# A change to a kernel

A Trainium2 kernel in raw Bass. Each change is traced through the code before it is run; then its result is given, and at the end why.

## The inputs

From the reference program:

~~~python
kernel_name = 'mk_xattn_seq_d2_seqx_r4_68b0c5'
~~~

The reference program's inputs, by name, type and shape:

~~~text
x: float32 [32, 128, 1024]
ctx_4096: float32 [32, 128, 1024]
L0_xattn_wq_rgb: float32 [128, 128]
L0_xattn_wk_rgb: float32 [128, 128]
L0_xattn_wv_rgb: float32 [128, 128]
L0_xattn_wq_point: float32 [128, 128]
L0_xattn_wk_point: float32 [128, 128]
L0_xattn_wv_point: float32 [128, 128]
L0_xattn_proj_r2p: float32 [128, 128]
L0_xattn_proj_p2r: float32 [128, 128]
L1_xattn_Wq: float32 [128, 128]
L1_xattn_bq: float32 [128]
L1_xattn_Wk: float32 [128, 128]
L1_xattn_bk: float32 [128]
L1_xattn_Wv: float32 [128, 128]
L1_xattn_bv: float32 [128]
L1_xattn_Wo: float32 [128, 128]
L1_xattn_bo: float32 [128]
L1_xattn_gn_w: float32 [128]
L1_xattn_gn_b: float32 [128]
~~~

## The kernel

This version passes the check below. Parts that the changes do not touch are left out, as marked.

~~~python
import concourse.bass as bass
from concourse import mybir
from concourse.alu_op_type import AluOpType as ALU
from contextlib import ExitStack
B, C, N, H = 32, 128, 1024, 8
EPS = 1e-5
PAIRS = B // 2
CH = N // C
HC = CH // 2
HALF = N // 2
QUADS = 4
H64 = C // 2
W32 = 32
TB = 4
PIECES = 4
# ... lines 16 to 19 left out
def cross_attention_pair_kernel(nc, x, y, weights, vectors, quad_rows, consts, out):
# ... lines 21 to 24 left out
    with ctx:
        def sb(name, shape, dt=f32):
            return ctx.enter_context(nc.sbuf_tensor(name, shape, dt))
        def pb(name, shape):
            return ctx.enter_context(nc.psum_tensor(name, shape, f32))
        def sem(name):
            return ctx.enter_context(nc.semaphore(name))
# ... lines 32 to 37 left out
        ident = cst[:, 0:C]
# ... lines 39 to 41 left out
        zero_eps = cst[:, k0:k0 + 4]
# ... lines 43 to 50 left out
        raw = [sb(f"raw{n}", [C, 2, N]) for n in range(4)]
        y_blocks = [sb(f"y_blocks{n}", [C, QUADS, N // QUADS]) for n in range(4)]
# ... lines 53 to 58 left out
        sk = sb("sk", [C, 2, C])
        smax = sb("smax", [C, 6])
        ssum = sb("ssum", [C, 6])
        sinv = sb("sinv", [C, 6])
# ... lines 63 to 69 stand in the diff
        cshift = [sb(f"cshift{n}", [C, 2]) for n in range(2)]
        pq_hi = [sb(f"pq_hi{n}", [C, 2, 2, C], f32r) for n in range(2)]
# ... lines 72 to 81 stand in the diff
        nscale = sb("nscale", [C, 2])
        nbias = sb("nbias", [C, 2])
        res = [sb(f"res{n}", [C, N]) for n in range(4)]
        tpx = [pb(f"tpx{n}", [C, HC, C]) for n in range(2)]
        gacc = pb("gacc", [C, HALF])
        mid = pb("mid", [C, 2, HALF])
        mid0, mid1 = mid[:, 0, :], mid[:, 1, :]
        stat = pb("stat", [C, HALF])
# ... lines 90 to 98 stand in the diff
        y_in = [sem(f"y_in{n}") for n in range(4)]
        blocks_in = [sem(f"blocks_in{n}") for n in range(4)]
        x_half_in = [sem(f"x_half_in{n}") for n in range(2)]
        y_half_in = [sem(f"y_half_in{n}") for n in range(2)]
        stored = [sem(f"stored{n}") for n in range(4)]
        prepared = sem("prepared")
        attn_zero = sem("attn_zero")
# ... lines 106 to 112 stand in the diff
        gram_ready = sem("gram_ready")
        u12_done = sem("u12_done")
        u3_done = sem("u3_done")
        u12_ready = sem("u12_ready")
# ... lines 117 to 139 left out
        split_hi = sem("split_hi")
        split_lo = sem("split_lo")
        o_done = sem("o_done")
        o_out = sem("o_out")
# ... lines 144 to 153 stand in the diff
        norm_ready = sem("norm_ready")
        normed = sem("normed")
        last_normed = sem("last_normed")
        def steps(eng, step):
# ... lines 158 to 164 left out
        BOTH = slice(0, 2)
        block = ctx.enter_context(nc.Block())
        @block.sync
        def _(sp):
            def load_x(h, n):
                sp.dma_start(raw[n][:, 0, :], x[4 * h + n]).then_inc(x_in[n], 16)
            def load_y(h, n):
                sp.dma_start(raw[n][:, 1, :], y[4 * h + n]).then_inc(y_in[n], 16)
            def load_blocks(h, n):
                blocks = y[4 * h + n].rearrange("(i c) (a m) -> i a c m", c=W32, a=QUADS)
                for i in range(QUADS):
                    sp.dma_start(y_blocks[n][:, i, :], blocks[i]).then_inc(blocks_in[n], 16)
            sp.dma_start(cst[:, :], consts).then_inc(consts_in, 16)
            for i in range(2):
                cols = slice(HALF * i, HALF * (i + 1))
                sp.dma_start(raw[0][:, 0, cols], x[0][:, cols]).then_inc(x_half_in[i], 16)
                sp.dma_start(raw[0][:, 1, cols], y[0][:, cols]).then_inc(y_half_in[i], 16)
            load_x(0, 1)
            load_y(0, 1)
            sp.dma_start(vec[:, :], vectors).then_inc(weights_in, 16)
            sp.dma_start(quad[:, :, :], quad_rows).then_inc(weights_in, 16)
            sp.dma_start(wt[:, :, :], weights).then_inc(weights_in, 16)
# ... lines 187 to 198 stand in the diff
                sp.wait_ge(split_lo, 2 * n + 2)
# ... lines 200 to 215 stand in the diff
                    if b == 1:
                        sp.wait_ge(last_normed, 2)
# ... lines 218 to 229 stand in the diff
                step(i, 0, True, True, True)
                step(i, 1, True, True, True)
            last = PAIRS // 2 - 1
            step(last, 0, True, True, True, refill=False)
            step(last, 1, True, True, True, refill=False)
            step(last + 1, 0, False, True, True)
            step(last + 1, 1, False, False, True)
            for n in range(4):
                sp.wait_ge(stored[n], 16 * (B // 4 + 1))
        @block.tensor
        def _(pe):
# ... lines 241 to 246 stand in the diff
            pe.wait_ge(ones_set, TB)
            def x_transpose(h, u, b, i):
                slot = 2 * u + b
                n = 2 * (4 * h + slot) + i
                if i == 0:
                    pe.wait_ge(x_in[slot], 16 * (h + 1))
                pe.wait_ge(xt_ready, n - 1)
                chunks = raw[slot][:, 0, :].rearrange("c (r m) -> c m r", m=CH)
# ... lines 255 to 281 stand in the diff
                if begin == 0 and end == CH:
                    pe.wait_ge(xt_ready, 2 * n + 2)
                    pe.wait_ge(yt_ready, 2 * n + 2)
                elif begin % HC == 0:
                    pe.wait_ge(xt_ready, 2 * n + begin // HC + 1)
                    pe.wait_ge(yt_ready, 2 * n + begin // HC + 1)
                if begin == 0 and not (isinstance(n, int) and n < 1):
                    pe.wait_ge(gram_ready, n)
                for c in range(begin, end):
                    mm = pe.matmul(gacc[:, 0:2 * C + 1], t[slot][:, c, C:2 * C], t[slot][:, c, :],
                                   start=(c == 0), stop=(c == CH - 1))
                if end == CH:
                    mm.then_inc(gram_done, 1)
            def out_half(h, u, b, half, last=False):
                bank = o_last[b][half] if last else oacc[half]
                slot = 2 * u + b
# ... lines 298 to 305 left out
                cols = slice(half * HALF, (half + 1) * HALF)
# ... lines 307 to 312 left out
                for s in range(2):
                    mm = pe.matmul(bank[:, :], pq_lo[u][:, b, s, :], xy_hi[slot][:, s, cols],
                                   start=False, stop=(s == 1))
                mm.then_inc(o_done, 1)
            def group_moments(p, bs=BOTH):
                pe.wait_ge(mom_ready, p + 1 + bs.start)
                pe.matmul(stat_mb[:, :, bs], mean_w, mom[:, :, bs], start=True, stop=True).then_inc(stat_done, 1)
            def u_products(p):
# ... lines 321 to 327 left out
                for a in range(2):
                    dst = mid0[:, a * 2 * C:(a + 1) * 2 * C]
                    mm = pe.matmul(dst, gram[:, a, 0:C], wt[:, 0:2, :], start=True, stop=True)
                mm.then_inc(u12_done, 1)
                for a in range(2):
                    mm = pe.matmul(mid1[:, a * C:(a + 1) * C], gram[:, a, C:2 * C], w("kT"), start=True, stop=True)
                mm.then_inc(u3_done, 1)
            def scores(p):
# ... lines 336 to 351 left out
                for j in range(4):
                    q = slice(W32 * j, W32 * (j + 1))
                    s3 = mid0[q, 4 * W32:6 * W32]
                    mm = pe.matmul(s3, w("bq_rows")[:, q], sk[:, :, q], start=False, stop=True)
                mm.then_inc(scores_done, 1)
            def z_operands(p):
                pe.wait_ge(attn_ready, p + 1)
            def z_products(p):
                for s in range(3):
                    for r in range(2):
                        i, a, name = ((0, s, "vp"), (1, s, "vr"))[r] if s < 2 else (2, r, "oT")
                        for g in range(2):
                            k = g ^ r
                            rows, cols = slice(H64 * g, H64 * (g + 1)), slice(H64 * k, H64 * (k + 1))
                            mm = pe.matmul(mid[cols, g, s * C:(s + 1) * C], attn[rows, 2 * i + a, :], w(name)[rows, :],
                                           start=True, stop=True, tile_position=(H64 * g, H64 * k))
                mm.then_inc(z_done, 1)
            def m_products(p, last):
# ... lines 370 to 372 left out
                pe.matmul(mid1[:, 0:2 * C], w("ppT"), z[:, 0, 0:2, :], start=True, stop=True)
                pe.matmul(mid1[:, 2 * C:4 * C], w_rot[:, 0, :], z[:, 1, 0:2, :], start=True, stop=True).then_inc(m12_done, 1)
                pe.matmul(mid0[:, 0:C], w("v"), z[:, 0, 2, :], start=True, stop=True)
                pe.matmul(mid0[:, C:2 * C], w_rot[:, 1, :], z[:, 1, 2, :], start=True, stop=True).then_inc(m3_done, 1)
                pe.wait_ge(abv_ready, p + 1)
                pe.matmul(mid0[:, 2 * C:2 * C + 2], w("oT"), abv[:, :], start=True, stop=True)\
                    .then_inc(wo_abv_done, 1)
            def pq_products(p):
                pe.wait_ge(n_ready, p + 1)
                for a in range(2):
                    for s in range(2):
                        k = 2 * a + s
                        mm = pe.matmul(mid1[:, k * C:(k + 1) * C], nmat[:, 1 - s, a, :], nmat[:, 2, a, :],
                                       start=True, stop=True)
                mm.then_inc(pq_done, 1)
# ... lines 388 to 445 stand in the diff
                    out_half(h - 1, u, 1, 1, True)
                    group_moments(p - 2, slice(1, 2))
            steps(pe, step)
        @block.scalar
        def _(act):
            def xt_out(h, u, b, i):
                slot = 2 * u + b
                n = 4 * h + slot
                act.wait_ge(x_transposed, 2 * n + i + 1)
                if i == 0 and not (isinstance(n, int) and n < TB):
                    act.wait_ge(gram_done, n - TB + 1)
                act.activation(t[slot][:, HC * i:HC * (i + 1), 0:C], tpx[i][:, :, :], ACT.Copy)\
                    .then_inc(xt_ready, 1)
            def keys_times_sums(p):
                if isinstance(p, int) and p < 1:
# ... lines 461 to 464 left out
                for a in range(2):
                    last = act.activation(sk[:, a, :], w("kT"), ACT.Copy, scale=gram[:, a, 2 * C:2 * C + 1])
                last.then_inc(sk_ready, 1)
            def norm_scale(p):
# ... lines 469 to 476 left out
            def u12_out(p):
                act.wait_ge(u12_done, p + 1)
                act.activation(u12[:, :, :, :], mid0[:, :], ACT.Copy).then_inc(u12_ready, 1)
            def exponent(p):
                act.wait_ge(shifted, p + 1)
                act.activation(probs[:, :, :], sc[:, :, :], ACT.Exp).then_inc(exp_ready, 1)
            def z_out_last(p):
                act.wait_ge(z_done, p + 1)
                bank = mid[:, 0, 0:3 * C].rearrange("p (s c) -> p s c", c=C)
                act.activation(z[0:H64, 0, :, :], bank[0:H64, :, :], ACT.Copy)
                act.activation(z[H64:C, 1, :, :], bank[H64:C, :, :], ACT.Copy).then_inc(z_ready, 1)
            def z_out(p):
                act.wait_ge(z_done, p + 1)
                act.activation(z[0:H64, :, :, :], mid[0:H64, :, 0:3 * C].rearrange("p r (s c) -> p r s c", c=C), ACT.Copy)
                act.activation(z[H64:C, :, :, :], mid[H64:C, ::-1, 0:3 * C].rearrange("p r (s c) -> p r s c", c=C),
                               ACT.Copy).then_inc(z_ready, 1)
            def pq_high(p, parity):
                act.wait_ge(pq_done, p + 1)
                act.activation(pq_hi[parity][:, :, :, :], mid1[:, :], ACT.Copy).then_inc(pqhi_ready, 1)
            def gram_out(p, b):
                n = 2 * p + b
                act.wait_ge(gram_done, n + 1)
                if b == 0 and not (isinstance(p, int) and p < 1):
                    act.wait_ge(u3_done, p)
                    act.wait_ge(u3_ready, p)
                    act.wait_ge(sk_ready, p)
                act.activation(gram[:, b, :], gacc[:, 0:2 * C + 1], ACT.Copy).then_inc(gram_ready, 1)
            def split_high(h, u, b, s, back):
                slot = 2 * u + b
# ... lines 506 to 513 left out
            def out_to_sbuf(h, u, b, half):
                n = 4 * h + 2 * u + b
                act.wait_ge(o_done, 2 * n + half + 1)
                if half == 0:
                    act.wait_ge(stored[2 * u + b], 16 * (h + 1))
                act.activation(res[2 * u + b][:, half * HALF:(half + 1) * HALF], oacc[half][:, :], ACT.Copy)\
                    .then_inc(o_out, 1)
            def normalise_last(h, u, b, halves):
                act.wait_ge(norm_ready, 2 * h + u + 2 + b)
                act.wait_ge(stored[2 * u + b], 16 * (h + 1))
                for half in halves:
                    last = act.activation(res[2 * u + b][:, half * HALF:(half + 1) * HALF], o_last[b][half][:, :],
                                          ACT.Identity, bias=nbias[:, b:b + 1], scale=nscale[:, b:b + 1])
                last.then_inc(normed, 1)
            def normalise(h, u, b):
# ... lines 529 to 534 stand in the diff
                    xt_out(h, u, 0, 0)
                    xt_out(h, u, 0, 1)
                    split_high(h, u, 0, 0, back)
                    xt_out(h, u, 1, 0)
                    split_high(h, u, 0, 1, back)
# ... lines 540 to 602 stand in the diff
        @block.vector
        def _(dve):
            dve.memset(warm[:, :], 0.0).then_inc(warm_set, 1)
            dve.memset(attn[:, :, :], 0.0).then_inc(attn_zero, 1)
# ... lines 607 to 609 left out
            dve.memset(gate[:, 2:3], 0.0).then_inc(normed, 2)
            dve.memset(gate[:, 8:9], 0.0).then_inc(x_in[0], 16)
            dve.memset(gate[:, 9:10], 0.0).then_inc(y_in[0], 16)
            dve.memset(gate[:, 7:8], 0.0).then_inc(norm_ready, 1)
            for n in range(4):
                dve.memset(gate[:, 3 + n:4 + n], 0.0).then_inc(stored[n], 16)
            dve.wait_ge(attn_zero, 1)
            def prepare():
# ... lines 618 to 620 left out
                dve.tensor_scalar(w("qpT"), w("qpT"), s0, None, ALU.mult).then_inc(prepared, 1)
                dve.tensor_scalar(w("qrT"), w("qrT"), s0, None, ALU.mult).then_inc(prepared, 1)
                dve.tensor_scalar(w("qT"), w("qT"), s1, None, ALU.mult).then_inc(prepared, 1)
                dve.tensor_scalar(w("bq_rows"), w("bq_rows"), s1, None, ALU.mult).then_inc(prepared, 1)
                dve.tensor_scalar(nbq[:, :], col("bq"), s1 * N, None, ALU.mult).then_inc(prepared, 1)
                dve.tensor_copy(mask6[:, 0:4, :], other_head.unsqueeze(1).broadcast_to([C, 4, W32]))
                dve.wait_ge(prepared, 5)
                for a in range(2):
                    last = dve.scalar_tensor_tensor(out=mask6[:, 4 + a, :], in0=bk32, scalar=nbq[:, :],
# ... lines 630 to 644 stand in the diff
                dst = t[slot][:, HC * i:HC * (i + 1), C:2 * C].rearrange("p m (i c) -> p m i c", c=W32)
                dve.transpose(dst, blocks[:, HC * i:HC * (i + 1)]).then_inc(yt_ready, 1)
            def pq_low(p, parity):
                dve.wait_ge(pqhi_ready, p + 1)
                dve.tensor_tensor(pq_lo[parity][:, :, :, :].rearrange("p a s c -> p (a s c)"), mid1[:, :],
                                  pq_hi[parity][:, :, :, :].rearrange("p a s c -> p (a s c)").bitcast(f32),
                                  ALU.subtract).then_inc(pqlo_ready, 1)
            def half_stats(h, u, b, half):
                n = 4 * h + 2 * u + b
                dve.wait_ge(o_out, 2 * n + half + 3)
                dve.bn_stats(hstat[:, b, half, :], res[2 * u + b][:, half * HALF:(half + 1) * HALF])\
                    .then_inc(hstat_ready, 1)
# ... lines 657 to 659 left out
            def half_moments(p, bs=BOTH):
                dve.wait_ge(hstat_ready, 4 * p + 2 * bs.stop)
                dve.memset(gate[:, 0:1], 0.0)
                for b in range(bs.start, bs.stop):
                    dve.bn_aggr(pstat[:, b, :], hstat[:, b, :, :]).then_inc(pstat_ready, 1)
            def partition_moments(p, u, bs=BOTH):
# ... lines 666 to 694 stand in the diff
                    dve.wait_ge(normed, 2 * p + 1)
                    dve.wait_ge(last_normed, 1)
                dve.tensor_scalar(nscale[:, b:b + 1], rstd[:, b:b + 1], col("gn_w"), None, ALU.mult)\
                    .then_inc(nscale_ready, 1)
                dve.wait_ge(nscale_ready, p + 1 + b)
                dve.scalar_tensor_tensor(out=nbias[:, b:b + 1], in0=cmu[:, b:b + 1], scalar=nscale[:, b:b + 1],
                                         in1=col("gn_b"), op0=ALU.mult, op1=ALU.add).then_inc(norm_ready, 1)
            def z_out_last(p):
                dve.wait_ge(z_done, p + 1)
                bank = mid[:, 1, 0:3 * C].rearrange("p (s c) -> p s c", c=C)
                dve.tensor_copy(z[0:H64, 1, :, :], bank[0:H64, :, :])
                dve.tensor_copy(z[H64:C, 0, :, :], bank[H64:C, :, :]).then_inc(z_bank1_ready, 1)
            def normalise_last(h, u, b, half):
                dve.wait_ge(norm_ready, 2 * h + u + 2 + b)
                dve.wait_ge(stored[2 * u + b], 16 * (h + 1))
                dve.tensor_scalar(res[2 * u + b][:, half * HALF:(half + 1) * HALF], o_last[b][half][:, :],
                                  nscale[:, b:b + 1], nbias[:, b:b + 1], ALU.mult, ALU.add).then_inc(last_normed, 1)
            def normalise(h, u, b):
                dve.wait_ge(norm_ready, 2 * h + u + 2)
                dve.tensor_scalar(res[2 * u + b][:, :], res[2 * u + b][:, :], nscale[:, b:b + 1], nbias[:, b:b + 1],
                                  ALU.mult, ALU.add).then_inc(last_normed, 1)
            def u3_out(p):
                dve.wait_ge(u3_done, p + 1)
                for a in range(2):
                    last = dve.scalar_tensor_tensor(out=u3[:, a, :], in0=w("bk_rows"),
                                                    scalar=gram[:, a, 2 * C:2 * C + 1],
                                                    in1=mid1[:, a * C:(a + 1) * C], op0=ALU.mult, op1=ALU.add)
                last.then_inc(u3_ready, 1)
            def shift_scores(p):
                dve.wait_ge(scores_done, p + 1)
                dve.tensor_tensor(sc[:, :, :], sc[:, :, :], mask6[:, :, :], ALU.add).then_inc(masked, 1)
                dve.wait_ge(masked, p + 1)
                dve.tensor_reduce(smax[:, :], sc[:, :, :], AX.X, ALU.max).then_inc(max_ready, 1)
                dve.wait_ge(max_ready, p + 1)
                dve.tensor_tensor(sc[:, :, :], sc[:, :, :], smax[:, :].unsqueeze(2).broadcast_to([C, 6, W32]),
                                  ALU.subtract).then_inc(shifted, 1)
            def softmax_out(p):
# ... lines 732 to 742 left out
                for j in range(QUADS):
                    q = slice(W32 * j, W32 * (j + 1))
                    half = slice(W32 * (j % 2), W32 * (j % 2 + 1))
                    last = dve.tensor_tensor(attn[q, :, half], probs[q, :, :],
# ... lines 747 to 750 left out
            def n12_out(p):
                dve.wait_ge(m12_done, p + 1)
                dve.tensor_tensor(nmat[:, 0:2, :, :].rearrange("p i a c -> p (i a) c"),
                                  mid1[:, :].rearrange("p (i c) -> p i c", c=C),
                                  ident.unsqueeze(1).broadcast_to([C, 4, C]), ALU.add)
            def n3_out(p):
                dve.wait_ge(m3_done, p + 1)
                dve.wait_ge(wo_abv_done, p + 1)
                dve.tensor_tensor(nmat[:, 2, :, :], mid0[:, 0:2 * C].rearrange("p (i c) -> p i c", c=C),
                                  ident.unsqueeze(1).broadcast_to([C, 2, C]), ALU.add).then_inc(n_ready, 1)
            def c_out(p, parity):
                dve.wait_ge(wo_abv_done, p + 1)
                dve.tensor_scalar(cshift[parity][:, :], mid0[:, 2 * C:2 * C + 2], col("bo"), None, ALU.add)\
                    .then_inc(c_ready, 1)
            def step(h, u, front, middle, back):
                p = 2 * h + u
# ... lines 767 to 829 stand in the diff
        @block.gpsimd
        def _(pool):
            pool.wait_ge(consts_in, 16)
            def split_low(h, u, b, s):
                slot = 2 * u + b
                pool.wait_ge(split_hi, 2 * (4 * h + slot) + s + 1)
                for c in range(PIECES):
                    cols = slice(c * N // PIECES, (c + 1) * N // PIECES)
                    piece = pool.tensor_tensor(xy_lo[slot][:, s, cols], raw[slot][:, s, cols],
                                               xy_hi[slot][:, s, cols].bitcast(f32), ALU.subtract)
                piece.then_inc(split_lo, 1)
            def deviation(p, bs=BOTH):
                pool.wait_ge(var_ready, p + 1 + bs.start)
                pool.tensor_tensor(rstd[:, bs], var[:, bs], neg_half[:, bs], ALU.pow).then_inc(rstd_ready, 1)
# ... lines 844 to 889 left out
~~~

## The check

Each version is built for the chip and then run in the instruction-level simulator with its race detector on. The run must end, and the outputs must be finite and agree with the reference within bounds. A version can fail by a data race, a semaphore race, a deadlock, NaN or inf, wrong values, a read of memory that it has not written, or a refusal by the build. The simulator fills memory that was never written with NaN and refuses most reads of bytes that still belong to an earlier tile. The race detector takes semaphore waits and drains, with what follows from them, as order. Queue order serves between TensorE's matmuls and transposes, except in the row-tile case below; on another engine it does not order a compute instruction's write after an earlier compute instruction's read, whatever the distance. It also counts as data races, when nothing orders them, two engines on one PSUM bank and 32-partition quadrant, reads included; two matmuls from different row tiles of one tiling mode into one bank and quadrant; and two Pool instructions in which different Q7 cores both read or both write the same 16 partitions, the cores being counted from each operand's start partition. A wait on an engine's compute instruction covers its earlier compute instructions. Most reads of SBUF or PSUM bytes last written under another tensor's name are refused, padding included.

## Change 1, to the kernel above

~~~diff
--- before.py
+++ after.py
@@ -63,7 +63,10 @@
         attn = sb("attn", [C, 6, H64])
         warm = sb("warm", [C, 4 * C])
         abv_m = sb("abv_m", [C, 2, W32])
-        abv_s = sb("abv_s", [C, 2])
+        square = sb("square", [C, 2])
+        gmean = sb("gmean", [C, 2])
+        gsquare = sb("gsquare", [C, 2])
+        gvar = sb("gvar", [C, 2])
         abv = sb("abv", [C, 2])
         z = sb("z", [C, 2, 3, C])
         nmat = sb("nmat", [C, 3, 2, C])
@@ -72,10 +75,7 @@
         pq_lo = [sb(f"pq_lo{n}", [C, 2, 2, C], f32r) for n in range(2)]
         gate = sb("gate", [1, 10])
         hstat = sb("hstat", [C, 2, 2, 6])
-        pstat = sb("pstat", [C, 2, 2])
         mom = sb("mom", [C, 2, 2])
-        gmom = sb("gmom", [C, 2, 2])
-        neg_var = sb("neg_var", [C, 2])
         var = sb("var", [C, 2])
         rstd = sb("rstd", [C, 2])
         cmu = sb("cmu", [C, 2])
@@ -90,9 +90,11 @@
         sc = mid0[:, 0:6 * W32].rearrange("p (i c) -> p i c", c=W32)
         probs = mid0[:, 6 * W32:12 * W32].rearrange("p (i c) -> p i c", c=W32)
         stat_mb = stat[:, 0:4].rearrange("p (m b) -> p m b", b=2)
+        pstat = stat[:, 8:12].rearrange("p (b m) -> p b m", m=2)
+        mean_s, abv_s = stat[:, 16:18], stat[:, 32:34]
         oacc = [pb(f"oacc{n}", [C, HALF]) for n in range(2)]
         o_last = [oacc, [gacc, mid1]]
-        y_first = [oacc, [mid0, mid1]]
+        y_early = [oacc, [mid0, mid1], oacc, oacc]
         consts_in = sem("consts_in")
         weights_in = sem("weights_in")
         x_in = [sem(f"x_in{n}") for n in range(4)]
@@ -106,7 +108,7 @@
         warm_set = sem("warm_set")
         ones_set = sem("ones_set")
         x_transposed = sem("x_transposed")
-        y_first_done = sem("y_first_done")
+        y_early_done = sem("y_early_done")
         xt_ready = sem("xt_ready")
         yt_ready = sem("yt_ready")
         gram_done = sem("gram_done")
@@ -144,10 +146,12 @@
         hstat_ready = sem("hstat_ready")
         pstat_ready = sem("pstat_ready")
         mean_ready = sem("mean_ready")
+        square_ready = sem("square_ready")
         mom_ready = sem("mom_ready")
         stat_done = sem("stat_done")
-        gmom_ready = sem("gmom_ready")
-        neg_var_ready = sem("neg_var_ready")
+        gmean_ready = sem("gmean_ready")
+        gsquare_ready = sem("gsquare_ready")
+        gvar_ready = sem("gvar_ready")
         var_ready = sem("var_ready")
         rstd_ready = sem("rstd_ready")
         nscale_ready = sem("nscale_ready")
@@ -187,12 +191,11 @@
             k = WNAMES.index("prT")
             sp.dma_start(w_rot[0:H64, :, :], weights[H64:C, k:k + 2, :]).then_inc(weights_in, 16)
             sp.dma_start(w_rot[H64:C, :, :], weights[0:H64, k:k + 2, :]).then_inc(weights_in, 16)
-            load_x(0, 2)
-            load_blocks(0, 2)
-            load_x(0, 3)
-            load_blocks(0, 3)
-            load_y(0, 2)
-            load_y(0, 3)
+            for n in range(2, 4):
+                load_x(0, n)
+                load_y(0, n)
+            for n in range(2):
+                load_blocks(1, n)
             def refill_slot(h, u, b, first):
                 n = 4 * h + 2 * u + b
                 sp.wait_ge(split_hi, 2 * n + 2)
@@ -200,16 +203,17 @@
                 sp.wait_ge(x_transposed, 2 * n + 2)
                 load_x(h + 1, 2 * u + b)
                 if first:
-                    sp.wait_ge(y_first_done, 2 * b + 2)
+                    sp.wait_ge(y_early_done, 2 * n + 2)
+                    load_y(h + 1, 2 * u + b)
+                    if u == 1:
+                        load_blocks(h + 1, 2 * u + b)
                 else:
                     sp.wait_ge(yt_ready, 2 * n + 2)
-                load_blocks(h + 1, 2 * u + b)
-                load_y(h + 1, 2 * u + b)
-            def store(h, u, b, front, middle):
+                    load_blocks(h + 1, 2 * u + b)
+                    load_y(h + 1, 2 * u + b)
+            def store(h, u, b, middle):
                 q = 4 * h + 2 * u + b - 4
-                if front:
-                    sp.wait_ge(normed, q + 3)
-                elif middle:
+                if middle:
                     sp.wait_ge((normed, last_normed)[b], (q + 3, 1)[b])
                 else:
                     sp.wait_ge(normed, q + 2)
@@ -218,12 +222,11 @@
                 sp.dma_start(out[q], res[2 * u + b][:, :]).then_inc(stored[2 * u + b], 16)
             def step(h, u, front, middle, back, refill=True):
                 if front and refill:
-                    refill_slot(h, u, 0, not middle)
-                if back:
-                    store(h, u, 0, front, middle)
-                    store(h, u, 1, front, middle)
-                if front and refill:
-                    refill_slot(h, u, 1, not middle)
+                    for b in range(2):
+                        refill_slot(h, u, b, isinstance(h, int) and h == 0)
+                if back and not front:
+                    store(h, u, 0, middle)
+                    store(h, u, 1, middle)
             step(0, 0, True, False, False)
             step(0, 1, True, True, False)
             with sp.Fori(1, PAIRS // 2 - 1) as i:
@@ -241,6 +244,9 @@
             def warm_up():
                 for k in range(WARM):
                     pe.matmul(oacc[0][:, 0:3 * C], warm[:, 0:C], warm[:, C:4 * C], start=True, stop=True)
+            def keep_warm(count):
+                for k in range(count):
+                    pe.matmul(tpx[0][:, 0, :], warm[:, 0:C], warm[:, C:2 * C], start=True, stop=True)
             pe.wait_ge(warm_set, 1)
             warm_up()
             pe.wait_ge(consts_in, 16)
@@ -255,27 +261,29 @@
                 for c in range(HC):
                     mm = pe.transpose(tpx[i][:, c, :], chunks[:, HC * i + c], ident)
                 mm.then_inc(x_transposed, 1)
-            def x_transpose_first(b, i):
-                if b == 0:
+            def x_transpose_early(n, i):
+                if n == 0:
                     pe.wait_ge(x_half_in[i], 16)
-                else:
-                    if i == 0:
-                        pe.wait_ge(x_in[1], 16)
-                    pe.wait_ge(xt_ready, i + 1)
+                elif i == 0:
+                    pe.wait_ge(x_in[n], 16)
+                if n > 0:
+                    pe.wait_ge(xt_ready, 2 * n - 1 + i)
                 for c in range(HC):
                     cols = slice((HC * i + c) * C, (HC * i + c + 1) * C)
-                    mm = pe.transpose(tpx[i][:, c, :], raw[b][:, 0, cols], ident)
+                    mm = pe.transpose(tpx[i][:, c, :], raw[n][:, 0, cols], ident)
                 mm.then_inc(x_transposed, 1)
-            def y_transpose_first(b, i):
-                if b == 0:
+            def y_transpose_early(n, i):
+                if n == 0:
                     pe.wait_ge(y_half_in[i], 16)
                 elif i == 0:
-                    pe.wait_ge(y_in[1], 16)
-                bank = y_first[b][i][:, :].rearrange("p (c r) -> p c r", r=C)
+                    pe.wait_ge(y_in[n], 16)
+                if n > 1:
+                    pe.wait_ge(yt_ready, (1, 5)[n - 2] + i)
+                bank = y_early[n][i][:, :].rearrange("p (c r) -> p c r", r=C)
                 for c in range(HC):
                     cols = slice((HC * i + c) * C, (HC * i + c + 1) * C)
-                    mm = pe.transpose(bank[:, c, :], raw[b][:, 1, cols], ident)
-                mm.then_inc(y_first_done, 1)
+                    mm = pe.transpose(bank[:, c, :], raw[n][:, 1, cols], ident)
+                mm.then_inc(y_early_done, 1)
             def gram_chunks(h, u, b, begin, end):
                 slot = 2 * u + b
                 n = 4 * h + slot
@@ -388,58 +396,75 @@
             def step(h, u, front, middle, back):
                 p = 2 * h + u
                 if front and not middle:
-                    x_transpose_first(0, 0)
-                    y_transpose_first(0, 0)
-                    x_transpose_first(0, 1)
-                    y_transpose_first(0, 1)
+                    x_transpose_early(0, 0)
+                    y_transpose_early(0, 0)
+                    x_transpose_early(0, 1)
+                    y_transpose_early(0, 1)
                     gram_chunks(h, u, 0, 0, 4)
-                    x_transpose_first(1, 0)
-                    y_transpose_first(1, 0)
+                    x_transpose_early(1, 0)
+                    y_transpose_early(1, 0)
                     gram_chunks(h, u, 0, 4, 8)
-                    x_transpose_first(1, 1)
-                    y_transpose_first(1, 1)
+                    x_transpose_early(1, 1)
+                    y_transpose_early(1, 1)
                     gram_chunks(h, u, 1, 0, 8)
-                if front and middle:
+                elif front and not back:
+                    x_transpose_early(2, 0)
+                    x_transpose_early(2, 1)
+                    y_transpose_early(2, 0)
+                    y_transpose_early(2, 1)
+                    u_products(p - 1)
+                    gram_chunks(h, u, 0, 0, 4)
+                    scores(p - 1)
+                    gram_chunks(h, u, 0, 4, 8)
+                    x_transpose_early(3, 0)
+                    x_transpose_early(3, 1)
+                    y_transpose_early(3, 0)
+                    y_transpose_early(3, 1)
+                    z_operands(p - 1)
+                    z_products(p - 1)
+                    gram_chunks(h, u, 1, 0, 4)
+                    m_products(p - 1, False)
+                    gram_chunks(h, u, 1, 4, 6)
+                    pq_products(p - 1)
+                    gram_chunks(h, u, 1, 6, 8)
+                elif front:
                     x_transpose(h, u, 0, 0)
                     x_transpose(h, u, 0, 1)
-                if middle:
                     u_products(p - 1)
-                if back and (front or middle):
                     out_half(h - 1, u, 0, 0)
-                if back and front:
                     out_half(h - 1, u, 0, 1)
-                if middle:
                     scores(p - 1)
-                if back and middle and not front:
+                    out_half(h - 1, u, 1, 0)
+                    out_half(h - 1, u, 1, 1)
+                    x_transpose(h, u, 1, 0)
+                    gram_chunks(h, u, 0, 0, 3)
+                    z_operands(p - 1)
+                    gram_chunks(h, u, 0, 3, 4)
+                    z_products(p - 1)
+                    gram_chunks(h, u, 0, 4, 8)
+                    x_transpose(h, u, 1, 1)
+                    group_moments(p - 2)
+                    m_products(p - 1, False)
+                    gram_chunks(h, u, 1, 0, 4)
+                    pq_products(p - 1)
+                    gram_chunks(h, u, 1, 4, 8)
+                elif middle:
+                    u_products(p - 1)
+                    out_half(h - 1, u, 0, 0)
+                    scores(p - 1)
                     out_half(h - 1, u, 0, 1)
                     out_half(h - 1, u, 1, 0)
                     out_half(h - 1, u, 1, 1)
                     z_operands(p - 1)
-                if back and front:
-                    out_half(h - 1, u, 1, 0)
-                    out_half(h - 1, u, 1, 1)
-                if front and middle:
-                    x_transpose(h, u, 1, 0)
-                    gram_chunks(h, u, 0, 0, 3)
-                    z_operands(p - 1)
-                    gram_chunks(h, u, 0, 3, 4)
-                if middle:
                     z_products(p - 1)
-                if front and middle:
-                    gram_chunks(h, u, 0, 4, 8)
-                    x_transpose(h, u, 1, 1)
-                if middle:
-                    m_products(p - 1, not front)
-                if back and (front or middle):
-                    group_moments(p - 2)
-                if front and middle:
-                    gram_chunks(h, u, 1, 0, 4)
-                if middle:
+                    keep_warm(4)
+                    m_products(p - 1, True)
+                    keep_warm(2)
                     pq_products(p - 1)
-                if front and middle:
-                    gram_chunks(h, u, 1, 4, 8)
-                if back and not front and not middle:
+                    keep_warm(2)
+                else:
                     out_half(h - 1, u, 0, 0, True)
+                    group_moments(p - 3)
                     out_half(h - 1, u, 0, 1, True)
                     out_half(h - 1, u, 1, 0, True)
                     group_moments(p - 2, slice(0, 1))
@@ -529,6 +554,10 @@
                 act.wait_ge(norm_ready, 2 * h + u + 2)
                 act.activation(res[2 * u + b][:, :], res[2 * u + b][:, :], ACT.Identity,
                                bias=nbias[:, b:b + 1], scale=nscale[:, b:b + 1]).then_inc(normed, 1)
+            def store(h, u, b):
+                q = 4 * h + 2 * u + b - 4
+                act.wait_ge(normed, q + 3)
+                act.dma_start(out[q], res[2 * u + b][:, :]).then_inc(stored[2 * u + b], 16)
             def step(h, u, front, middle, back):
                 p = 2 * h + u
                 if front and not middle:
@@ -540,63 +569,62 @@
                     gram_out(p, 0)
                     xt_out(h, u, 1, 1)
                     split_high(h, u, 1, 0, back)
+                    split_high(h, u, 1, 1, back)
                     gram_out(p, 1)
                     keys_times_sums(p)
-                if middle:
+                elif front and not back:
+                    xt_out(h, u, 0, 0)
+                    xt_out(h, u, 0, 1)
                     u12_out(p - 1)
-                if front and middle:
+                    split_high(h, u, 0, 0, back)
+                    exponent(p - 1)
+                    gram_out(p, 0)
+                    xt_out(h, u, 1, 0)
+                    xt_out(h, u, 1, 1)
+                    z_out(p - 1)
+                    split_high(h, u, 0, 1, back)
+                    split_high(h, u, 1, 0, back)
+                    pq_high(p - 1, 1 - u)
+                    gram_out(p, 1)
+                    keys_times_sums(p)
+                    split_high(h, u, 1, 1, back)
+                elif front:
+                    u12_out(p - 1)
                     xt_out(h, u, 0, 0)
-                if back and (front or middle):
                     out_to_sbuf(h - 1, u, 0, 0)
-                if front and middle:
                     xt_out(h, u, 0, 1)
-                if front and middle and not back:
-                    split_high(h, 0, 1, 1, False)
-                if back and front:
                     out_to_sbuf(h - 1, u, 0, 1)
                     split_high(h, u, 0, 0, back)
-                if middle:
                     exponent(p - 1)
-                if back and middle and not front:
-                    out_to_sbuf(h - 1, u, 0, 1)
-                if back and middle:
                     out_to_sbuf(h - 1, u, 1, 0)
-                if back and front:
                     split_high(h, u, 0, 1, back)
-                if back and middle:
                     out_to_sbuf(h - 1, u, 1, 1)
-                if front and middle:
                     xt_out(h, u, 1, 0)
-                if back and front:
                     split_high(h, u, 1, 0, back)
-                if front and middle:
                     z_out(p - 1)
-                if middle and not front:
-                    z_out_last(p - 1)
-                if front and middle:
                     gram_out(p, 0)
                     xt_out(h, u, 1, 1)
-                if front and middle and not back:
-                    split_high(h, u, 0, 0, back)
-                if back and front:
                     split_high(h, u, 1, 1, back)
-                if middle:
-                    pq_high(p - 1, 1 - u)
-                if back and (front or middle):
                     norm_scale(p - 2)
                     normalise(h - 1, u, 0)
-                if front and middle and not back:
-                    split_high(h, u, 0, 1, back)
-                if front and middle:
+                    pq_high(p - 1, 1 - u)
+                    store(h, u, 0)
                     gram_out(p, 1)
-                if back and front:
                     normalise(h - 1, u, 1)
-                if front and middle:
                     keys_times_sums(p)
-                if front and middle and not back:
-                    split_high(h, u, 1, 0, back)
-                    split_high(h, u, 1, 1, back)
-                if back and not front and not middle:
+                    store(h, u, 1)
+                elif middle:
+                    u12_out(p - 1)
+                    out_to_sbuf(h - 1, u, 0, 0)
+                    exponent(p - 1)
+                    out_to_sbuf(h - 1, u, 0, 1)
+                    out_to_sbuf(h - 1, u, 1, 0)
+                    out_to_sbuf(h - 1, u, 1, 1)
+                    z_out_last(p - 1)
+                    pq_high(p - 1, 1 - u)
+                    norm_scale(p - 2)
+                    normalise(h - 1, u, 0)
+                else:
                     normalise_last(h - 1, u, 0, range(2))
                     normalise_last(h - 1, u, 1, range(1))
             steps(act, step)
@@ -630,15 +658,15 @@
                                                     in1=other_head, op0=ALU.mult, op1=ALU.add)
                 last.then_inc(prepared, 1)
                 dve.wait_ge(prepared, 6)
-            def y_first_out(b, i):
-                dve.wait_ge(y_first_done, 2 * b + i + 1)
-                dve.tensor_copy(t[b][:, HC * i:HC * (i + 1), C:2 * C],
-                                y_first[b][i][:, :].rearrange("p (c r) -> p c r", r=C)).then_inc(yt_ready, 1)
+            def y_early_out(n, i):
+                dve.wait_ge(y_early_done, 2 * n + i + 1)
+                dve.tensor_copy(t[n][:, HC * i:HC * (i + 1), C:2 * C],
+                                y_early[n][i][:, :].rearrange("p (c r) -> p c r", r=C)).then_inc(yt_ready, 1)
             def y_transpose(h, u, b, i):
                 slot = 2 * u + b
                 n = 4 * h + slot
                 if i == 0:
-                    dve.wait_ge(blocks_in[slot], 16 * QUADS * (h if u == 0 else h + 1))
+                    dve.wait_ge(blocks_in[slot], 16 * QUADS * h)
                     if not (isinstance(n, int) and n < TB):
                         dve.wait_ge(gram_done, n - TB + 1)
                 blocks = y_blocks[slot][:, :, :].rearrange("p i (c m) -> p m i c", c=W32)
@@ -666,29 +694,25 @@
                 count = p + 1 + bs.start
                 dve.wait_ge(pstat_ready, 2 * p + bs.stop)
                 dve.wait_ge(c_ready, p + 1)
+                dve.tensor_tensor(mean_s[:, bs], pstat[:, bs, 0], cshift[u][:, bs], ALU.add)
                 dve.tensor_tensor(mom[:, 0, bs], pstat[:, bs, 0], cshift[u][:, bs], ALU.add).then_inc(mean_ready, 1)
                 dve.wait_ge(mean_ready, count)
-                for b in range(bs.start, bs.stop):
-                    mean = mom[:, 0, b:b + 1]
-                    last = dve.scalar_tensor_tensor(out=mom[:, 1, b:b + 1], in0=mean, scalar=mean, in1=pstat[:, b, 1:2],
-                                                    op0=ALU.mult, op1=ALU.add)
-                last.then_inc(mom_ready, 1)
-            def moments_out(p, bs=BOTH):
-                dve.wait_ge(stat_done, p + 1 + bs.start)
-                dve.tensor_tensor(gmom[:, :, bs], stat_mb[:, :, bs], zero_eps.rearrange("p (m b) -> p m b", b=2)[:, :, bs],
-                                  ALU.add).then_inc(gmom_ready, 1)
-            def neg_variance(p, u, bs=BOTH):
-                dve.wait_ge(gmom_ready, p + 1 + bs.start)
-                for b in range(bs.start, bs.stop):
-                    mean = gmom[:, 0, b:b + 1]
-                    last = dve.scalar_tensor_tensor(out=neg_var[:, b:b + 1], in0=mean, scalar=mean,
-                                                    in1=gmom[:, 1, b:b + 1], op0=ALU.mult, op1=ALU.subtract)
-                last.then_inc(neg_var_ready, 1)
-                dve.wait_ge(norm_ready, p + 1 + bs.start)
-                dve.tensor_tensor(cmu[:, bs], cshift[u][:, bs], gmom[:, 0, bs], ALU.subtract)
-            def variance(p, bs=BOTH):
-                dve.wait_ge(neg_var_ready, p + 1 + bs.start)
-                dve.tensor_scalar(var[:, bs], neg_var[:, bs], -1.0, EPS, ALU.mult, ALU.max).then_inc(var_ready, 1)
+                dve.tensor_tensor(square[:, bs], mean_s[:, bs], mom[:, 0, bs], ALU.mult).then_inc(square_ready, 1)
+                dve.wait_ge(square_ready, count)
+                dve.tensor_tensor(mom[:, 1, bs], pstat[:, bs, 1], square[:, bs], ALU.add).then_inc(mom_ready, 1)
+            def variance(p, u, bs=BOTH):
+                count = p + 1 + bs.start
+                dve.wait_ge(stat_done, count)
+                dve.tensor_copy(gmean[:, bs], stat_mb[:, 0, bs]).then_inc(gmean_ready, 1)
+                dve.wait_ge(gmean_ready, count)
+                dve.tensor_tensor(gsquare[:, bs], stat_mb[:, 0, bs], gmean[:, bs], ALU.mult).then_inc(gsquare_ready, 1)
+                dve.wait_ge(gsquare_ready, count)
+                dve.scalar_tensor_tensor(out=gvar[:, bs], in0=stat_mb[:, 1, bs], scalar=EPS, in1=gsquare[:, bs],
+                                         op0=ALU.add, op1=ALU.subtract).then_inc(gvar_ready, 1)
+                dve.wait_ge(gvar_ready, count)
+                dve.wait_ge(norm_ready, count)
+                dve.tensor_scalar(var[:, bs], gvar[:, bs], EPS, None, ALU.max).then_inc(var_ready, 1)
+                dve.tensor_tensor(cmu[:, bs], cshift[u][:, bs], stat_mb[:, 0, bs], ALU.subtract)
             def norm_scale_last(p, b):
                 dve.wait_ge(rstd_ready, p + 1 + b)
                 if b == 0:
@@ -767,63 +791,68 @@
                 if front and not middle:
                     for b in range(2):
                         for i in range(2):
-                            y_first_out(b, i)
+                            y_early_out(b, i)
                     prepare()
-                if front and middle:
+                elif front and not back:
+                    y_early_out(2, 0)
+                    y_early_out(2, 1)
+                    u3_out(p - 1)
+                    shift_scores(p - 1)
+                    softmax_out(p - 1)
+                    y_early_out(3, 0)
+                    y_early_out(3, 1)
+                    n12_out(p - 1)
+                    n3_out(p - 1)
+                    c_out(p - 1, 1 - u)
+                    pq_low(p - 1, 1 - u)
+                elif front:
                     y_transpose(h, u, 0, 0)
-                if middle:
                     u3_out(p - 1)
-                if front and middle:
                     y_transpose(h, u, 0, 1)
-                if back and (front or middle):
                     half_stats(h - 1, u, 0, 0)
-                if middle:
                     shift_scores(p - 1)
-                if back and front:
                     half_stats(h - 1, u, 0, 1)
-                if middle:
                     softmax_out(p - 1)
-                if front and middle:
                     y_transpose(h, u, 1, 0)
-                if back and middle and not front:
-                    half_stats(h - 1, u, 0, 1)
-                if back and (front or middle):
                     half_stats(h - 1, u, 1, 0)
                     half_stats(h - 1, u, 1, 1)
                     half_moments(p - 2)
                     partition_moments(p - 2, u)
-                if front and middle:
                     y_transpose(h, u, 1, 1)
-                if middle and not front:
-                    z_out_last(p - 1)
-                if middle:
+                    variance(p - 2, u)
                     n12_out(p - 1)
                     n3_out(p - 1)
                     c_out(p - 1, 1 - u)
-                if back and (front or middle):
-                    moments_out(p - 2)
-                    neg_variance(p - 2, u)
-                    variance(p - 2)
-                if middle:
                     pq_low(p - 1, 1 - u)
-                if middle and not front:
-                    normalise(h - 1, u, 1)
-                if back and not front and not middle:
+                elif middle:
+                    u3_out(p - 1)
+                    half_stats(h - 1, u, 0, 0)
+                    shift_scores(p - 1)
+                    softmax_out(p - 1)
+                    half_stats(h - 1, u, 0, 1)
+                    z_out_last(p - 1)
+                    half_stats(h - 1, u, 1, 0)
+                    n12_out(p - 1)
+                    n3_out(p - 1)
+                    c_out(p - 1, 1 - u)
+                    half_stats(h - 1, u, 1, 1)
+                    pq_low(p - 1, 1 - u)
+                    half_moments(p - 2)
+                    partition_moments(p - 2, u)
+                    variance(p - 2, u)
+                else:
                     half_stats_last(h - 1, u, 0, 0)
                     half_stats_last(h - 1, u, 0, 1)
                     half_moments(p - 2, slice(0, 1))
                     partition_moments(p - 2, u, slice(0, 1))
+                    normalise(h - 1, 0, 1)
                     half_stats_last(h - 1, u, 1, 0)
-                    moments_out(p - 2, slice(0, 1))
-                    neg_variance(p - 2, u, slice(0, 1))
-                    variance(p - 2, slice(0, 1))
+                    variance(p - 2, u, slice(0, 1))
                     norm_scale_last(p - 2, 0)
                     half_stats_last(h - 1, u, 1, 1)
                     half_moments(p - 2, slice(1, 2))
                     partition_moments(p - 2, u, slice(1, 2))
-                    moments_out(p - 2, slice(1, 2))
-                    neg_variance(p - 2, u, slice(1, 2))
-                    variance(p - 2, slice(1, 2))
+                    variance(p - 2, u, slice(1, 2))
                     norm_scale_last(p - 2, 1)
                     normalise_last(h - 1, u, 1, 1)
             steps(dve, step)
~~~

### Trace

1. The diff, in order.
- SBUF: `abv_s`, `pstat`, `gmom`, `neg_var` go; `square`, `gmean`, `gsquare`, `gvar` come.
- PSUM bank `stat` gains `pstat` (columns 8:12), `mean_s` (16:18), `abv_s` (32:34).
- `y_first` becomes `y_early` with four entries; semaphores are renamed or added.
- SP: new load order, `refill_slot` branches on h == 0, and `store` moves partly to ACT.
- PE: `keep_warm`, early transposes for slots 0 to 3, reordered steps.
- ACT: reordered steps and `store`.
- DVE: `y_early_out`, a `blocks_in` count, new moment chain, one merged `variance`, reordered steps.

2. Blocks and y loads. Does each slot get block data before `y_transpose`? The wait is `16 * QUADS * h`, so 64 at h=1. Slots 0 and 1 get `load_blocks(1, n)` in the prologue; slots 2 and 3 get it in the h=0, u=1 refill. At h=1 the refill loads h=2, giving 128. Overwriting `y_blocks` waits `yt_ready` 2n+2. At h=0, overwriting raw y waits `y_early_done` 2n+2 and the split waits. Counts agree.

3. Early banks. Slot 2 uses `oacc[i]` after `yt_ready` 1+i, the copy of slot 0 half i. Slot 3 waits 5+i, the copy of slot 2 half i. `tpx[i]` for slot 2 waits `xt_ready` 3+i, exactly `xt_out` of slot 1 half i. Slot 1's `mid0`/`mid1` copies are numbers 3 and 4, and PE waits `yt_ready` 4 in gram(1) before `u_products`. Slot 3's `oacc` copies are 7 and 8, covered by gram(3). These close.

4. Progress in step(0,1). Do queues block each other? PE needs slot 2 copies, which DVE issues first and ACT issues first. `scores` needs `u12_out`, `u3_out`, both ahead. `exponent` needs `shifted`, issued after scores. `z_products` needs `softmax_out`, issued before `y_early_out(3, ...)`. No printed cycle.

5. `keep_warm` writes `tpx[0]` in step(8,0). The last ACT reader is `xt_out(7,1,1,0)`, and PE waited on its `xt_ready` in `gram_chunks` for n=31. Bank and operands are legal, and `warm` was set at the start.

6. Stores. ACT stores q=0..27 after `normed` q+3; q=27 needs 30, which is 2+28. SP stores q=28 at 31 and q=29 at `last_normed` 1. Each slot reaches 16 + 8*16 = 144, the final wait. `normalise(7,0,1)` on DVE now runs in step(8,1) and waits `norm_ready` 16, which follows `norm_scale(14)`. `norm_scale_last(15,0)` waits `last_normed` 1, issued earlier. It closes.

7. `stat` bank sharing. DVE writes `abv_s`, `pstat` and `mean_s`; PE writes `stat_mb`. `group_moments` waits `mom_ready`, and that increment is on the last DVE instruction of the chain, so it covers earlier ones. From there to `stat_done` DVE runs only `y_transpose` in the front step, which touches SBUF. In step(8,1) it runs `normalise` and `half_stats_last(...,1,0)`, which reads `gacc`. The users of `abv_s` in `softmax_out` are in left-out lines; the printed neighbours keep that function before `partition_moments` on the same queue.

8. Operand legality. The Trainium skill's PSUM page allows VectorE one PSUM tensor input and 4-byte writes. `mean_s` takes `pstat` and `cshift`; `square` takes `mean_s` and `mom`; `gsquare` takes `stat_mb` and `gmean`; `gvar` takes `stat_mb` and `gsquare`. One PSUM input each, fp32 throughout.

9. Reads after writes in the chain. `mean_s` is written before the `mean_ready` increment, so the wait covers it. `gmean`, `gsquare` and `gvar` each have their own wait. The value is m2 + EPS - mean², clamped at EPS, equal to the removed chain.

10. Tail counts. DVE `variance(14)` in step(8,0) waits `stat_done` 15. PE now gives it in step(8,1) through `group_moments(p - 3)`, p=17, after `out_half(7,1,0,0,True)`. That product needs `pq_low(15)`, which DVE issued before `variance(14)`. Then 15 b0 gives 16 and b1 gives 17. No cycle.

11. `cmu`. Who guards it now? The removed code wrote `cmu` in `neg_variance`, before `variance` with `.then_inc(var_ready, 1)`. Pool's `deviation` waits `var_ready` and increments `rstd_ready`, so that chain covered `cmu`. The new lines are `dve.tensor_scalar(var[:, bs], ...).then_inc(var_ready, 1)`, then `dve.tensor_tensor(cmu[:, bs], ...)` with no increment. The write now follows the signal, and a wait covers only earlier instructions.

12. First trip of step 11: h=1, u=0, p=2. DVE runs `variance(0, 0)`: `var_ready` 1, then `cmu`. Pool sees 1 and raises `rstd_ready`. ACT is at `norm_scale(0)`, which produces `nscale` and `nbias`; the `nbias` formula in `norm_scale_last` is cmu*nscale + gn_b. DVE and ACT have no queue order between them, and the Trainium skill says engines synchronise only through semaphores.

13. Could another wait cover `cmu`? DVE's next increments are `n_ready`, `c_ready` and `pqlo_ready`. ACT reaches `n_ready`, the first of them, through `pq_done` in `pq_high`, which the diff now places after `norm_scale` and `normalise`. Its nearest printed preceding waits are those of `gram_out` for slot 0 (`gram_done`, `u3_done`, `u3_ready`, `sk_ready`) and on `x_transposed`, whose DVE ancestors precede `variance`. Lines 469 to 476 hold the body of `norm_scale` and are left out; `cmu` never had an increment of its own.

14. In the tail, `norm_scale_last` runs on DVE and waits `nscale_ready` from an instruction after `cmu`, so that path is ordered. The fault concerns the ACT path, pairs 0 to 14.

15. Forecast. Loads, banks, counts and legality close. What remains is `cmu` written after `var_ready` and read across engines behind `rstd_ready`. That is an unordered write and read on the first back step. Stale values could follow, but the race would be met first. The left-out ACT lines are the only uncertainty.

Verdict before the run: it fails with a data race (chance of passing: 13 in 100).

### Result

The version failed with a data race.

~~~text
RaceCondition: Single-core race (core 0)
READ(cmu) without proper synchronization with prior op WRITE(cmu) which is DVE instruction #83, but this READ is only synchronized with DVE instructions through #82.
Prior Instruction I-1543 : DVE TensorTensor out=[dt.float32@cmu_set:[[2, 128], [1, 2]]] in=[dt.float32@cshift0_set:[[2, 128], [1, 2]], dt.float32@stat_set:[[512, 128], [1, 2]]] op=AluOpType.subtract 
Current Instruction I-1159 : ACT Activation wait:S[nscale_ready]>=R[Activation_tmp_1147] out=[dt.float32@nbias_set:[[2, 128], [1, 1]]] in=[dt.float32@cmu_set:[[2, 128], [1, 1]], dt.float32@vec_set+3:[[4, 128], [1, 1]], dt.float32@nscale_set:[[2, 128], [1, 1]], 0] func=ActivationFunctionType.Identity 
~~~

## Trying a fix

Step 11 found it. DVE #83 is the `cmu` write, I-1543; ACT's I-1159, which writes `nbias`, is covered only through #82, likely the `var` write carrying `var_ready`. A repair must put the `cmu` write before that increment, still after the `norm_ready` wait.

~~~diff
--- before.py
+++ after.py
@@ -712,6 +712,6 @@
                 dve.wait_ge(gvar_ready, count)
                 dve.wait_ge(norm_ready, count)
+                dve.tensor_tensor(cmu[:, bs], cshift[u][:, bs], stat_mb[:, 0, bs], ALU.subtract)
                 dve.tensor_scalar(var[:, bs], gvar[:, bs], EPS, None, ALU.max).then_inc(var_ready, 1)
-                dve.tensor_tensor(cmu[:, bs], cshift[u][:, bs], stat_mb[:, 0, bs], ALU.subtract)
             def norm_scale_last(p, b):
                 dve.wait_ge(rstd_ready, p + 1 + b)
~~~

`var_ready` now covers `cmu`, and Pool's `rstd_ready` carries that order to ACT. The `norm_ready` wait still stands before the write, so the previous reader is finished. It also lets the next `norm_ready` cover the read of `cshift`. No count, operand or size changes, and no wait is added. The remaining risk is a second race in the reordered steps or in the shared `stat` bank, which the first message could have hidden. Chance of passing: 82 in 100.

The patched version passed the check.

The pass confirms that the two reordered lines suffice in the simulator; the patched version was not run on a chip. The swap cures the fault and adds no wait. It gives up the overlap of the `cmu` write with Pool's `deviation`. "A repair must put the `cmu` write before that increment" is too strong: `.then_inc(var_ready, 1)` could move to the `cmu` write instead. The forecast's "the previous reader is finished" guesses at `norm_scale`'s left-out body.

## Why change 1 failed

The deciding rule is the check's: a wait on an engine's compute instruction covers that instruction and its earlier compute instructions, so a later write needs an increment on it or after it that reaches a reader on another engine. Before the change `neg_variance` wrote `cmu` before `variance` raised `var_ready`, and that order alone made the write complete for ACT's read.

The Trainium skill's architecture page says that engines synchronise only through semaphores, so on a chip ACT may read the old `cmu` and shift the outputs.

The trace in hindsight. The forecast was right. Step 11 decided it, and steps 12 and 13 carried it to ACT and excluded another cover.

These numbers hold when recounted: `normed` 30 for q = 27, 144 for each slot's `stored`, `norm_ready` 16 after pair 14, `stat_done` 15, 16 and 17, and pairs 0 to 14 on the ACT path.

Step 7 rested on left-out lines for `softmax_out` and `half_stats_last`, and steps 12 and 13 for the body of `norm_scale`. The message settles that body's read of `cmu`. Step 15 was wrong to call the left-out ACT lines the only uncertainty, since steps 7 and 9 also rested on parts that are not printed. Step 9's equality assumed what the constant `zero_eps` holds, which is not printed. The pass of the patched version supports steps 2 to 10 in the simulator, though agreement within bounds does not prove an exact equality.

To carry over. When helper functions are merged or reordered, list every unsignalled write that relied on a later instruction's increment, and check that for each reader some increment on the write, or on a later compute instruction or drain of its engine, still reaches that reader, directly or through other waits. It need not be the increment that covered the write before.
